# A change to a kernel

A Trainium2 kernel in Tile. Each change is traced through the code before it is run; then its result is given, and at the end why.

## The inputs

From the reference program:

~~~python
kernel_name = 'mk_sandwich_d1_jaxref_r4_da72ca'
_drawn_inputs = setup_inputs
def setup_inputs(seed: int=0):
    np.random.seed(seed)
    _w = jnp.asarray
    def _L0_attn_setup():
        import jax, jax.numpy as jnp
        import numpy as np
        DIM = 256
        DIM_HEAD = 64
        HEADS = DIM // DIM_HEAD
        B, N = (2, 512)
        LN_EPS = 1e-05
        RMS_EPS = 1e-08
        def _rmsnorm(x, gamma):
            d = x.shape[-1]
            norm = jnp.linalg.norm(x, axis=-1, keepdims=True) * d ** (-0.5)
            return x / jnp.maximum(norm, RMS_EPS) * gamma
        def _layernorm(x, gamma, beta):
            mu = jnp.mean(x, axis=-1, keepdims=True)
            var = jnp.var(x, axis=-1, keepdims=True)
            return (x - mu) * jax.lax.rsqrt(var + LN_EPS) * gamma + beta
        key = jax.random.key(seed)
        ks = jax.random.split(key, 8)
        s = DIM ** (-0.5)
        return {'x': jax.random.normal(ks[0], (B, N, DIM), dtype=jnp.float32), 'ln_gamma': jnp.ones((DIM,), jnp.float32), 'ln_beta': jnp.zeros((DIM,), jnp.float32), 'q_gamma': jnp.ones((DIM_HEAD,), jnp.float32), 'k_gamma': jnp.ones((DIM_HEAD,), jnp.float32), 'w_q': jax.random.normal(ks[1], (DIM, DIM), jnp.float32) * s, 'w_k': jax.random.normal(ks[2], (DIM, DIM), jnp.float32) * s, 'w_v': jax.random.normal(ks[3], (DIM, DIM), jnp.float32) * s, 'w_o': jax.random.normal(ks[4], (DIM, DIM), jnp.float32) * s, 'b_o': jnp.zeros((DIM,), jnp.float32)}
    _L0_attn_in = _L0_attn_setup()
    def _L0_ffn_setup():
        import jax, jax.numpy as jnp
        import numpy as np
        B, S, H, E = (2, 2048, 256, 8)
        SCALE = 0.5
        key = jax.random.key(seed)
        k1, k2 = jax.random.split(key)
        x = jax.random.normal(k1, (B, S, H), dtype=jnp.float32)
        gate_w = jax.random.normal(k2, (E, H), dtype=jnp.float32) * 0.02
        coeff = SCALE * (1.0 + 0.05 * jnp.arange(E, dtype=jnp.float32))
        expert_w = coeff[:, None, None] * jnp.eye(H, dtype=jnp.float32)
        return {'x': x, 'gate_w': gate_w, 'expert_w': expert_w}
    _L0_ffn_in = _L0_ffn_setup()
    _d = {'L0_attn_x': _L0_attn_in['x'], 'L0_attn_ln_gamma': _L0_attn_in['ln_gamma'], 'L0_attn_ln_beta': _L0_attn_in['ln_beta'], 'L0_attn_q_gamma': _L0_attn_in['q_gamma'], 'L0_attn_k_gamma': _L0_attn_in['k_gamma'], 'L0_attn_w_q': _L0_attn_in['w_q'], 'L0_attn_w_k': _L0_attn_in['w_k'], 'L0_attn_w_v': _L0_attn_in['w_v'], 'L0_attn_w_o': _L0_attn_in['w_o'], 'L0_attn_b_o': _L0_attn_in['b_o'], 'L0_ffn_gate_w': _L0_ffn_in['gate_w'], 'L0_ffn_expert_w': _L0_ffn_in['expert_w']}
    _x0 = _d['L0_attn_x']
    _d['L0_attn_x'] = jax.random.normal(jax.random.fold_in(jax.random.key(seed), 1), (2, 2048, 256), dtype=_x0.dtype)
    del _x0
    return _d
def setup_inputs(seed=0):
    import zlib
    import numpy as np
    out = dict(_drawn_inputs(seed))
    spreads = {'L0_attn_ln_gamma': (1.0, 0.2),
     'L0_attn_ln_beta': (0.0, 0.1),
     'L0_attn_q_gamma': (1.0, 0.2),
     'L0_attn_k_gamma': (1.0, 0.2),
     'L0_attn_b_o': (0.0, 0.1)}
    factors = {}
    for name, (base, spread) in spreads.items():
        noise = np.random.default_rng([zlib.crc32(name.encode()), seed]).standard_normal(out[name].shape)
        drawn = base * np.exp(spread * noise) if base else spread * noise
        out[name] = jnp.asarray(drawn.astype(out[name].dtype))
    for name, factor in factors.items():
        out[name] = (out[name] * factor).astype(out[name].dtype)
    return out
~~~

## The kernel

This version passes the check below. Parts that the changes do not touch are left out, as marked.

~~~python
from contextlib import ExitStack
import concourse.bass as bass
import concourse.tile as tile
from concourse import mybir
from concourse.masks import make_identity, make_upper_triangular
from concourse._compat import with_exitstack
F32 = mybir.dt.float32
I32 = mybir.dt.int32
U32 = mybir.dt.uint32
AF = mybir.ActivationFunctionType
ALU = mybir.AluOpType
AX = mybir.AxisListType
LN_EPS = 1e-5
RMS_EPS = 1e-8
GAMMA_MAX = 5.0
@with_exitstack
def kernel_body(
    ctx: ExitStack,
    tc: tile.TileContext,
    x: bass.AP,
    ln_gamma: bass.AP,
    ln_beta: bass.AP,
# ... lines 23 to 32 left out
):
    nc = tc.nc
    P = 128
    B, N, D = x.shape
    E = gate_w.shape[0]
    DH = q_gamma.shape[0]
    H = D // DH
    NCH = D // P
    NT = N // P
    NTT = B * NT
    KB = 512
    NKB = N // KB
    QT4 = KB // P
    XG = 4
    HP = P // DH
    const = ctx.enter_context(tc.tile_pool(name="const", bufs=1))
    store = ctx.enter_context(tc.tile_pool(name="store", bufs=1))
    x_f = x.rearrange("b n d -> (b n) d")
    out_f = out.rearrange("b n d -> (b n) d")
    xs = {}
    def load_x(g, pool, tag="xg", bufs=2):
        if pool:
            xs[g] = pool.tile([P, XG, D], F32, tag=tag, name=f"x{g}", bufs=bufs)
        else:
            xs[g] = xs[g - 2]
        nc.sync.dma_start(
            out=xs[g],
            in_=x_f[g * XG * P : (g + 1) * XG * P, :].rearrange("(c p) d -> p c d", p=P),
        )
    def x_tile(t):
        return xs[t // XG][:, t % XG, :]
    gq_all = const.tile([P, DH], F32, tag="gq_all", name="gq_all")
    gk_all = const.tile([P, DH], F32, tag="gk_all", name="gk_all")
# ... lines 66 to 68 left out
    def load_raw(raw, src, name, eng=nc.scalar):
        w = raw.tile([P, NCH, D], F32, tag="wraw", name=name)
        eng.dma_start(out=w, in_=src.rearrange("(c p) i -> p c i", p=P))
        return w
    g_ln = const.tile([P, NCH], F32, tag="g_ln", name="g_ln")
    b_ln = const.tile([P, NCH], F32, tag="b_ln", name="b_ln")
# ... lines 75 to 78 left out
    raw = early.enter_context(tc.tile_pool(name="raw_w", bufs=2))
    wq_raw = load_raw(raw, w_q, "wq_raw")
    wk_raw = load_raw(raw, w_k, "wk_raw")
    ident = const.tile([P, P], F32, tag="ident", name="ident")
    make_identity(nc, ident)
    eps = const.tile([P, 1], F32, tag="eps", name="eps")
    nc.gpsimd.memset(eps, LN_EPS)
    mhalf = const.tile([P, 2 * H], F32, tag="mhalf", name="mhalf")
    nc.gpsimd.memset(mhalf, -0.5)
    ones = const.tile([P, 1], F32, tag="ones", name="ones")
    nc.gpsimd.memset(ones, 1.0)
    eidx = const.tile([P, E], F32, tag="eidx", name="eidx")
    for e in range(E):
        nc.gpsimd.memset(eidx[:, e : e + 1], float(e - E))
    g_q = const.tile([P, 1], F32, tag="g_q", name="g_q")
    g_k = const.tile([P, 1], F32, tag="g_k", name="g_k")
# ... lines 95 to 97 left out
    bo = const.tile([P, D], F32, tag="bo", name="bo")
    nc.gpsimd.dma_start(out=bo, in_=b_o.partition_broadcast(P))
    gate_raw = const.tile([E, D], F32, tag="gate_raw", name="gate_raw")
    nc.gpsimd.dma_start(out=gate_raw, in_=gate_w)
    gqk = const.tile([P, DH], F32, tag="gqk", name="gqk")
    nc.vector.tensor_tensor(gqk, gq_all, gk_all, ALU.mult)
    gqk2 = const.tile([P, DH], F32, tag="gqk2", name="gqk2")
    nc.vector.tensor_tensor(gqk2, gqk, gqk, ALU.mult)
    gmx2 = const.tile([P, 1], F32, tag="gmx2", name="gmx2")
    nc.vector.tensor_reduce(gmx2, gqk2, AX.X, ALU.max)
    bounded = const.tile([P, 1], I32, tag="bounded", name="bounded")
    nc.vector.tensor_scalar(bounded, gmx2, GAMMA_MAX**2, None, ALU.is_le)
    bound = const.tile([P, 1], F32, tag="bound", name="bound")
    nc.scalar.activation(bound, gmx2, AF.Sqrt, scale=float(DH))
    nbound = const.tile([P, 1], F32, tag="nbound", name="nbound")
    nc.vector.tensor_scalar(nbound, bound, -1.0, None, ALU.mult)
    wqkT = const.tile([P, NCH, 2, D], F32, tag="wqkT", name="wqkT")
    wvT = const.tile([P, NCH, D], F32, tag="wvT", name="wvT")
    woT = const.tile([P, NCH, D], F32, tag="woT", name="woT")
    gateT = const.tile([P, NCH, E], F32, tag="gateT", name="gateT")
    def turn_weight(w, pt, dst):
        for ic in range(NCH):
            for oc in range(NCH):
                nc.tensor.transpose(
                    pt[:, ic * NCH + oc, :], w[:, oc, ic * P : (ic + 1) * P], ident
                )
        nc.vector.tensor_copy(dst, pt.rearrange("p (i o) c -> p i (o c)", i=NCH))
    psum_w = early.enter_context(
        tc.tile_pool(name="psum_w", bufs=2, space=bass.MemoryType.PSUM)
    )
    for i, (w, name) in enumerate(((wq_raw, "pt_wq"), (wk_raw, "pt_wk"))):
        pt = psum_w.tile([P, KB // P, P], F32, tag="ps_w", name=name)
        turn_weight(w, pt, wqkT[:, :, i, :])
    early.close()
    def turn_gate(pt):
        for ic in range(NCH):
            nc.tensor.transpose(
                pt[:, ic, :E], gate_raw[:, ic * P : (ic + 1) * P], ident[:E, :E]
            )
        nc.vector.tensor_copy(gateT, pt[:, :NCH, :E])
    def choose(small, pg, t, pick=None):
        top = small.tile([P, 1], F32, tag="top", name=f"top{t}")
        nc.vector.tensor_reduce(top, pg, AX.X, ALU.max)
        tied = small.tile([P, E], F32, tag="tied", name=f"tied{t}")
        nc.vector.scalar_tensor_tensor(tied, pg, top, eidx, ALU.is_equal, ALU.mult)
        first = small.tile([P, 1], F32, tag="first", name=f"first{t}")
        nc.vector.tensor_reduce(first, tied, AX.X, ALU.min)
        if pick is None:
            pick = small.tile([P, E], F32, tag="pick", name=f"pick{t}")
        nc.vector.tensor_scalar(pick, eidx, first, None, ALU.is_equal)
        return pick
    def bounded_path():
        psum = path.enter_context(
            tc.tile_pool(name="psum_b", bufs=1, space=bass.MemoryType.PSUM)
        )
        raw = path.enter_context(tc.tile_pool(name="raw_b", bufs=2))
        wv_raw = load_raw(raw, w_v, "wv_raw", nc.sync)
        wo_raw = load_raw(raw, w_o, "wo_raw", nc.sync)
        small = path.enter_context(tc.tile_pool(name="small_b", bufs=8))
        kv = path.enter_context(tc.tile_pool(name="kv", bufs=2))
# ... lines 158 to 167 left out
        wk = path.enter_context(tc.tile_pool(name="wk", bufs=2))
        route = path.enter_context(tc.tile_pool(name="route", bufs=1))
        dram = path.enter_context(
            tc.tile_pool(name="dram", bufs=1, space=bass.MemoryType.DRAM)
        )
        weTd = dram.tile([E, P, NCH, D], F32, tag="weTd", name="weTd")
        g_q8 = route.tile([P, 1], F32, tag="g_q8", name="g_q8")
        before = route.tile([P, P], F32, tag="before", name="before")
        allones = route.tile([P, P], F32, tag="allones", name="allones")
        col = route.tile([P, P], F32, tag="col", name="col")
        col128 = route.tile([P, NT + E], F32, tag="col128", name="col128")
        token = route.tile([P, NT], F32, tag="token", name="token")
        def four(ps):
            return ps.rearrange("p (a c) -> p a c", c=P)
        def turn_values():
            turn_weight(wv_raw, four(ps_m("pt_wv")), wvT)
            yield
        def turn_rest():
            nc.gpsimd.tensor_scalar(g_q8, g_q, DH**-0.5, None, ALU.mult)
            yield
            turn_weight(wo_raw, four(ps_m("pt_wo")), woT)
            turn_gate(four(ps_m("pt_gate")))
            yield
        def tables():
            make_upper_triangular(nc, before, 1.0, diag=False)
            nc.gpsimd.memset(allones, 1.0)
            for r, step, per_partition in ((col, 1, 0), (col128, P, 0), (token, P, 1)):
                nc.gpsimd.iota(
                    r,
                    [[step, r.shape[-1]]],
                    base=0,
                    channel_multiplier=per_partition,
                    allow_small_or_imprecise_dtypes=True,
                )
            yield
        def ps_m(name):
            return psum.tile([P, KB], F32, tag="ps_m", name=name, bufs=3)
        def ps_s(name):
            return psum.tile([P, HP, KB], F32, tag="ps_s", name=name, bufs=2)
        def rsqrt(dst, src, scale, shift, op):
            n = src.shape[-1]
            t = small.tile([P, 2 * H], F32, tag="rs_t", name="rs_t")
            nc.vector.tensor_scalar(t[:, :n], src, scale, shift, ALU.mult, op)
            nc.gpsimd.tensor_tensor(dst, t[:, :n], mhalf[:, :n], ALU.pow)
        def moments(src, name):
            st = small.tile([P, nc.vector.BN_STATS_DIM], F32, tag="st", name=f"st_{name}")
            nc.vector.bn_stats(st, src)
            mv = small.tile([P, nc.vector.BN_AGGR_DIM], F32, tag="mv", name=f"mv_{name}")
            nc.vector.bn_aggr(mv, st)
            rs = small.tile([P, 1], F32, tag="rs", name=f"rs_{name}")
            return mv, rs
        def norm(src, name, shift=None):
            mv, rs = moments(src, name)
            if shift is None:
                shift = small.tile([P, 1], F32, tag="shift", name=f"shift_{name}")
            if attending:
                rsqrt(rs, mv[:, 1:2], 1.0, LN_EPS, ALU.add)
                nc.gpsimd.tensor_scalar(shift, mv[:, 0:1], rs, -1.0, ALU.mult, ALU.mult)
            else:
                sd = small.tile([P, 1], F32, tag="sd", name=f"sd_{name}")
                nc.scalar.activation(sd, mv[:, 1:2], AF.Sqrt, bias=eps)
                nc.vector.reciprocal(rs, sd)
                nc.vector.tensor_scalar(shift, mv[:, 0:1], rs, -1.0, ALU.mult, ALU.mult)
            return rs, shift
        class Batch:
            def __init__(self, b):
                self.b = b
                self.QT = [None] * NKB
                self.done = set()
                self.KT = kv.tile([P, NCH, N], F32, tag="KT", name=f"KT{b}")
                self.V = kv.tile([P, NT, D], F32, tag="V", name=f"V{b}")
        def project(bt, t):
# ... lines 240 to 244 left out
            xn = wk.tile([P, D], F32, tag="xn", name=f"xn_{n}")
            nc.vector.tensor_scalar(xn, src, mv[:, 0:1], rs, ALU.subtract, ALU.mult)
            yield
            pt = ps_m(f"pt_x{n}")
            for c in range(NCH):
                nc.tensor.transpose(
                    pt[:, c * P : (c + 1) * P], xn[:, c * P : (c + 1) * P], ident
                )
            xnT = wk.tile([P, NCH, P], F32, tag="xnT", name=f"xnT_{n}")
            for c in range(NCH):
                nc.scalar.activation(
                    xnT[:, c, :],
                    pt[:, c * P : (c + 1) * P],
                    AF.Identity,
                    bias=b_ln[:, c : c + 1],
                    scale=g_ln[:, c : c + 1],
                )
            yield
            pqk = ps_m(f"pqk{n}")
            for c in range(NCH):
                nc.tensor.matmul(
                    pqk,
                    xnT[:, c, :],
# ... lines 268 to 270 left out
                )
            pv = ps_m(f"pv{n}")
            for c in range(NCH):
                nc.tensor.matmul(
                    pv[:, :D],
                    xnT[:, c, :],
# ... lines 277 to 280 left out
            qk = wk.tile([P, 2 * D], F32, tag="qk", name=f"qk_{n}", bufs=4)
            nc.scalar.copy(qk, pqk)
            nc.scalar.copy(bt.V[:, t, :], pv[:, :D])
            sq = wk.tile([P, 2 * D], F32, tag="sq", name=f"sq_{n}", bufs=1)
            nc.scalar.activation(sq, qk, AF.Square)
            yield
            ss = small.tile([P, 2 * H], F32, tag="ss", name=f"ss_{n}")
# ... lines 288 to 290 left out
            rn = small.tile([P, 2 * H], F32, tag="rn", name=f"rn_{n}")
# ... lines 292 to 294 left out
            nc.vector.tensor_tensor(
                qk3, qk3, rn.unsqueeze(2).to_broadcast([P, 2 * H, DH]), ALU.mult
            )
            yield
            pt = ps_m(f"pt_qk{n}")
            for c in range(2 * NCH):
                nc.tensor.transpose(
                    pt[:, c * P : (c + 1) * P], qk[:, c * P : (c + 1) * P], ident
                )
            cols = bass.ts(t, P)
            qb, j = divmod(t, QT4)
            if bt.QT[qb] is None:
                bt.QT[qb] = kv.tile([P, NCH, KB], F32, tag="QT", name=f"QT{n}", bufs=NKB + 1)
            pt3 = pt.rearrange("p (c n) -> p c n", n=P)
            qt = bt.QT[qb][:, :, bass.ts(j, P)]
            nc.scalar.activation(
                bt.KT[:, :, cols], pt3[:, NCH : 2 * NCH, :], AF.Copy, scale=g_k
            )
            if bt.b == 0:
                nc.vector.tensor_scalar(qt, pt3[:, :NCH, :], g_q8, None, ALU.mult)
            else:
                nc.scalar.activation(qt, pt3[:, :NCH, :], AF.Copy, scale=g_q8)
            bt.done.add(t)
            yield
        def expert_weights(e):
            w = load_raw(raw, expert_w[e], f"we_raw{e}")
            yield
            yield
            wt = raw.tile([P, NCH, D], F32, tag="wraw", name=f"weT{e}")
            turn_weight(w, four(ps_m(f"pt_we{e}")), wt)
            nc.sync.dma_start(out=weTd[e], in_=wt)
            yield
        weD = None
        ring = None
        ring_free = [True] * (NT // NCH)
        def load_experts():
            nonlocal weD, ring
            ring = kv.tile([P, NT, D], F32, tag="V", name="ring")
            weD = kv.tile([P, NCH, E, D], F32, tag="KT", name="weD")
            for e in range(E):
                nc.sync.dma_start(out=weD[:, :, e, :], in_=weTd[e])
            yield
        class Group:
            def __init__(self, name, n):
                self.name, self.T, self.S, self.met = name, n, n + E - 1, 0
                self.picks = route.tile([P, n, E], F32, tag=f"picks{name}", name=f"picks{name}")
                self.pos = route.tile([P, n], U32, tag=f"pos{name}", name=f"pos{name}")
                self.src = route.tile([P, self.S], U32, tag=f"src{name}", name=f"src{name}")
                self.exp = route.tile([P, self.S], I32, tag=f"exp{name}", name=f"exp{name}")
                self.away = route.tile([P, n], F32, tag=f"away{name}", name=f"away{name}")
                rows = dict(x2=n * P, x2n=n * P, fn=self.S * P)
                for k, v in rows.items():
                    setattr(self, k, dram.tile([v, D], F32, tag=k + name, name=k + name))
        def order(gr):
            T, S, n = gr.T, gr.S, gr.name
            ps = ps_m(f"rank{n}")
            picks = gr.picks.rearrange("p t e -> p (t e)")
            nc.tensor.matmul(ps[:, : T * E], before, picks, start=True, stop=True)
            nc.tensor.matmul(ps[:, P : P + T * E], allones, picks, start=True, stop=True)
            rank = ps[:, : T * E].rearrange("p (t e) -> p t e", e=E)
            count = ps[:, P : P + T * E].rearrange("p (t e) -> p t e", e=E)
            def te(name):
                return wk.tile([P, NT, E], F32, tag="te", name=f"{name}{n}", bufs=3)[:, :T, :]
            upto = te("count")
            nc.vector.tensor_copy(upto, count)
            k = 1
            while k < T:
                more = te(f"upto{k}_")
                nc.vector.tensor_copy(more[:, :k, :], upto[:, :k, :])
# ... lines 364 to 368 left out
            over = wk.tile([P, E, NT], F32, tag="over", name=f"over{n}", bufs=1)[:, :, :T]
# ... lines 370 to 375 left out
            tiles = small.tile([P, E], F32, tag="tiles", name=f"tiles{n}")
# ... lines 377 to 379 left out
            while k < E:
                more = small.tile([P, E], F32, tag="tiles", name=f"end{k}_{n}")
# ... lines 382 to 385 left out
            start = small.tile([P, E], F32, tag="start", name=f"start{n}")
# ... lines 387 to 390 left out
            nc.vector.scalar_tensor_tensor(
                w, start.unsqueeze(1).to_broadcast([P, T, E]), float(P), w, ALU.mult, ALU.add
            )
            nc.vector.tensor_tensor(w, w, gr.picks, ALU.mult)
            pos = small.tile([P, NT], F32, tag="pos", name=f"posf{n}", bufs=1)[:, :T]
            nc.vector.tensor_reduce(pos, w, AX.X, ALU.add)
            nc.vector.tensor_copy(gr.pos, pos)
            yield
            sl = wk.tile([P, NT + E, E - 1], F32, tag="over", name=f"sl{n}", bufs=1)[:, :S, :]
# ... lines 400 to 405 left out
            exp = small.tile([P, NT + E], F32, tag="exp", name=f"expf{n}", bufs=1)[:, :S]
            nc.vector.tensor_reduce(exp, sl, AX.X, ALU.add)
            nc.vector.tensor_copy(gr.exp, exp)
            ge = wk.tile([P, NT, NT + E], F32, tag="ge", name=f"ge{n}", bufs=1)[:, :T, : S + 1]
# ... lines 410 to 415 left out
            tile_1 = small.tile([P, NT], F32, tag="t1", name=f"t1{n}", bufs=1)[:, :T]
            nc.vector.tensor_reduce(tile_1, ge, AX.X, ALU.add)
            row = small.tile([P, NT], F32, tag="row", name=f"row{n}", bufs=1)[:, :T]
            nc.vector.tensor_scalar(row, tile_1, -float(P), float(P), ALU.mult, ALU.add)
            nc.vector.tensor_tensor(row, row, pos, ALU.add)
            ids = wk.tile([P, NT, NT + E], F32, tag="ids", name=f"ids{n}", bufs=1)[:, :T, :S]
            nc.vector.tensor_tensor(ids, ge[:, :, :S], ge[:, :, 1:], ALU.subtract)
            nc.vector.tensor_tensor(
                ids, ids, token[:, :T].unsqueeze(2).to_broadcast([P, T, S]), ALU.mult
            )
            inrow = []
            for t in range(0, T, QT4):
                eq = wk.tile([P, 2 * D], F32, tag="qk", name=f"inrow{n}_{t}", bufs=4)
# ... lines 429 to 436 left out
            yield
            ps = ps_m(f"src{n}")
            for t in range(T):
                nc.tensor.matmul(
                    ps[:, :S],
                    inrow[t // QT4][:, t % QT4, :],
# ... lines 443 to 448 left out
            for j in range(S):
                at += 0.5 if at >= len(steps) // PAIR + lead else 1
                queue.append((at, early(places(gr, j))))
            for t in range(T):
                at += 0.5 if at >= len(steps) // PAIR + lead else 1
                queue.append((at + 4, early(collect(gr, t))))
            queue.sort(key=lambda q: q[0])
            yield
        def places(gr, j):
            n = f"{gr.name}{j}"
            xg = wk.tile([P, D], F32, tag="xgath", name=f"xg{n}", bufs=7)
            nc.gpsimd.indirect_dma_start(
                out=xg,
                out_offset=None,
                in_=gr.x2n[:, :],
                in_offset=bass.IndirectOffsetOnAxis(ap=gr.src[:, j : j + 1], axis=0),
                bounds_check=gr.T * P - 1,
# ... lines 466 to 476 left out
            w = ring[:, slot * NCH : (slot + 1) * NCH, :]
            nc.sync.dma_start(
                out=w, in_=weTd[bass.ds(e, 1)].rearrange("e p c d -> p (e c) d")
            )
            yield
            if attending:
                yield
            pt = ps_m(f"pt_g{n}")
            for c in range(NCH):
                nc.tensor.transpose(
                    pt[:, c * P : (c + 1) * P], xg[:, c * P : (c + 1) * P], ident
                )
            xT = wk.tile([P, NCH, P], F32, tag="xT", name=f"xT{n}", bufs=5)
            nc.scalar.copy(xT, pt[:, :D].rearrange("p (c n) -> p c n", n=P))
            yield
            pe = ps_m(f"pe{n}")
            for c in range(NCH):
                nc.tensor.matmul(
                    pe[:, :D], xT[:, c, :], w[:, c, :], start=(c == 0), stop=(c == NCH - 1)
                )
            ring_free[slot] = True
            f = wk.tile([P, D], F32, tag="fl", name=f"f{n}", bufs=5)
            nc.vector.tensor_tensor(f, pe[:, :D], xg, ALU.add)
            scale, shift = norm(f, f"f{n}")
            yield
            fn = wk.tile([P, D], F32, tag="fn", name=f"fn{n}")
            nc.scalar.activation(fn, f, AF.Identity, bias=shift, scale=scale)
            nc.sync.dma_start(out=gr.fn[j * P : (j + 1) * P, :], in_=fn)
            yield
        def collect(gr, t):
            n = f"{gr.name}{t}"
            rows = slice(t * P, (t + 1) * P)
            fn = wk.tile([P, D], F32, tag="fg", name=f"fg{n}")
            nc.gpsimd.indirect_dma_start(
                out=fn,
                out_offset=None,
                in_=gr.fn[:, :],
                in_offset=bass.IndirectOffsetOnAxis(ap=gr.pos[:, t : t + 1], axis=0),
                bounds_check=gr.S * P - 1,
                oob_is_err=False,
            )
            x2 = wk.tile([P, D], F32, tag="xr", name=f"x2g{n}")
            nc.sync.dma_start(out=x2, in_=gr.x2[rows, :])
            yield
            yield
            o = wk.tile([P, D], F32, tag="o", name=f"og{n}")
            nc.vector.scalar_tensor_tensor(
                o, x2, gr.away[:, t : t + 1], fn, ALU.add, ALU.add
            )
            tt = gr.first + t
            nc.sync.dma_start(out=out_f[tt * P : (tt + 1) * P, :], in_=o)
            yield
        def tokens(bt, qb, j, oTs, rts, gr):
            tt = bt.b * NT + qb * QT4 + j
            pys = ps_s(f"py{tt}")
            for c in range(NCH):
                for r in range(HP):
                    rows = slice(r * DH, (r + 1) * DH)
                    nc.tensor.matmul(
                        pys[:, r, c * D : (c + 1) * D],
                        oTs[c][rows, bass.ts(j, P)],
                        woT[rows, c, :],
                        start=True,
                        stop=True,
                    )
            y = bo
            for c in range(NCH):
                for r in range(HP):
                    z = wk.tile([P, D], F32, tag="y", name=f"y{tt}_{c}_{r}", bufs=3)
                    nc.vector.scalar_tensor_tensor(
# ... lines 547 to 549 left out
                        y,
                        ALU.mult,
                        ALU.add,
                    )
                    y = z
            xr = wk.tile([P, D], F32, tag="xr", name=f"xr{tt}")
            nc.sync.dma_start(out=xr, in_=x_f[tt * P : (tt + 1) * P, :])
            if gr:
                away = gr.away[:, tt - gr.first : tt - gr.first + 1]
            else:
                away = small.tile([P, 1], F32, tag="away", name=f"away{tt}")
            scale, _ = norm(y, f"z{tt}", away)
            yield
            x2 = wk.tile([P, D], F32, tag="x2", name=f"x2_{tt}", bufs=4)
            nc.vector.scalar_tensor_tensor(x2, y, scale, xr, ALU.mult, ALU.add)
            scale, shift = norm(x2, f"y{tt}")
            yield
            x2n = wk.tile([P, D], F32, tag="x2n", name=f"x2n{tt}", bufs=3)
            nc.scalar.activation(x2n, x2, AF.Identity, bias=shift, scale=scale)
            if gr:
                rows = slice((tt - gr.first) * P, (tt - gr.first + 1) * P)
                nc.sync.dma_start(out=gr.x2[rows, :], in_=x2)
                nc.sync.dma_start(out=gr.x2n[rows, :], in_=x2n)
            yield
            pt = ps_m(f"pt_f{tt}")
            for c in range(NCH):
                nc.tensor.transpose(
                    pt[:, c * P : (c + 1) * P], x2n[:, c * P : (c + 1) * P], ident
                )
            xT = wk.tile([P, NCH, P], F32, tag="xT", name=f"xT{tt}", bufs=5)
            nc.scalar.copy(xT, pt[:, :D].rearrange("p (c n) -> p c n", n=P))
            yield
            pg = ps_m(f"pg{tt}")
            for c in range(NCH):
                nc.tensor.matmul(
                    pg[:, :E],
                    xT[:, c, :],
                    gateT[:, c, :],
                    start=(c == 0),
                    stop=(c == NCH - 1),
                )
            pick = choose(small, pg[:, :E], tt, gr and gr.picks[:, tt - gr.first, :])
            yield
            if gr:
# ... lines 594 to 598 left out
            f = x2n
            EB = KB // D
            for g in range(E // EB):
                pe = ps_m(f"pe{tt}_{g}")
                for c in range(NCH):
                    nc.tensor.matmul(
                        pe,
                        xT[:, c, :],
                        weD[:, c, g * EB : (g + 1) * EB, :].rearrange("p e d -> p (e d)"),
                        start=(c == 0),
                        stop=(c == NCH - 1),
                    )
                for i in range(EB):
                    e = g * EB + i
                    tag = ("f", 2) if e < E - 1 else ("fl", 5)
                    z = wk.tile([P, D], F32, tag=tag[0], name=f"f{tt}_{e}", bufs=tag[1])
                    nc.vector.scalar_tensor_tensor(
                        z,
                        pe[:, i * D : (i + 1) * D],
                        pick[:, e : e + 1],
                        f,
                        ALU.mult,
                        ALU.add,
                    )
                    f = z
            scale, shift = norm(f, f"f{tt}")
            both = small.tile([P, 1], F32, tag="both", name=f"both{tt}")
            nc.gpsimd.tensor_tensor(both, shift, away, ALU.add)
            yield
            o = wk.tile([P, D], F32, tag="o", name=f"o{tt}")
            nc.vector.scalar_tensor_tensor(o, f, scale, x2, ALU.mult, ALU.add)
            nc.vector.tensor_scalar(o, o, both, None, ALU.add)
            nc.sync.dma_start(out=out_f[tt * P : (tt + 1) * P, :], in_=o)
            yield
        queue, running = [], []
        def early(g):
            firsts.add(g)
            return g
        firsts, begun = set(), {}
        def between(now):
            new = []
            while queue and queue[0][0] <= now:
                new.append(queue.pop(0)[1])
                if new[-1] in firsts:
                    next(new[-1])
            old = running[:]
            running.extend(new)
            due = old + [g for g in new if g not in firsts]
            begun.update((g, now) for g in new)
            if now < NT + 4:
# ... lines 649 to 655 left out
        steps = [
            (b, qb, c, kc)
            for b in range(B)
            for qb in range(NKB)
            for c in range(NCH)
            for kc in range(NT)
        ]
        groups = []
        for name, first, n in (("A", 0, NT), ("B", NT, NT - QT4)):
            groups.append(Group(name, n))
            groups[-1].first = first
        queue.append((NT + NT * NKB + 4, load_experts()))
        queue.append((2, turn_values()))
        queue.append((3, turn_rest()))
        queue.append((NT + 4, tables()))
        PAIR = 2
        def fetch(g):
            load_x(g, None)
            yield
        def projected(t):
            return NT + 4 + 3 * t
        for t in range(NT):
            queue.append((projected(t), project(batches[1], t)))
        for g in range(2, NTT // XG):
            last = (g - 1) * XG - 1
            queue.append((last + 1 if last < NT else projected(last - NT) + 1, fetch(g)))
        for e in range(E):
            queue.append((NT + 2 * e, expert_weights(e)))
        queue.sort(key=lambda q: q[0])
        def ready(i):
            b, qb, c, kc = steps[i]
            return batches[b].done.issuperset({kc, *range(qb * QT4, (qb + 1) * QT4)})
        def scores(i):
            b, qb, c, kc = steps[i]
            bt = batches[b]
            s = ps_s(f"s{i}")
            for r in range(HP):
                rows = slice(r * DH, (r + 1) * DH)
                nc.tensor.matmul(
                    s[:, r, :],
                    bt.KT[rows, c, bass.ts(kc, P)],
                    bt.QT[qb][rows, c, :],
                    start=True,
                    stop=True,
                )
            p = wk.tile([P, HP, KB], F32, tag="p", name=f"p{i}", bufs=5)
            nc.scalar.activation(p, s, AF.Exp, bias=nbound)
            return p
        def block_sums(i, acc, rt):
            sm = ps_m(f"sm{i}")
            for r in range(HP):
                for j in range(QT4):
                    nc.tensor.matmul(
                        sm[:, r * QT4 + j : r * QT4 + j + 1],
                        acc[:, r, bass.ts(j, P)],
# ... lines 711 to 713 left out
                    )
            nc.vector.reciprocal(rt, sm[:, : HP * QT4])
            yield
        def add(i, p):
            nonlocal acc, first
            kc = steps[i][3]
            if kc == 0:
                first = p
            elif kc == 1:
                acc = wk.tile([P, HP, KB], F32, tag="acc", name=f"acc{i}", bufs=2)
                nc.vector.tensor_tensor(acc, first, p, ALU.add)
            else:
                nc.vector.tensor_tensor(acc, acc, p, ALU.add)
        def weigh(i, p):
            nonlocal po
            b, qb, c, kc = steps[i]
            if kc == 0:
                po = psum.tile([P, KB], F32, tag="ps_o", name=f"po{i}", bufs=1)
            for r in range(HP):
                h = c * HP + r
                nc.tensor.matmul(
                    po[r * DH : (r + 1) * DH, :],
                    batches[b].V[:, kc, h * DH : (h + 1) * DH],
# ... lines 737 to 739 left out
                )
        po = acc = first = None
        oTs, rts = [], []
        attending = True
        now = lead = 0
        while not all(ready(i) for i in range(PAIR)):
            between(now)
            now += 1
        held = [scores(i) for i in range(PAIR)]
        for g in range(len(steps) // PAIR):
            mine = range(g * PAIR, (g + 1) * PAIR)
            then = [i + PAIR for i in mine if i + PAIR < len(steps)]
            while not all(ready(i) for i in then):
                between(now)
                now += 1
            lead = now - g
            ahead = [scores(i) for i in then]
            for i, p in zip(mine, held):
                add(i, p)
# ... lines 759 to 764 left out
            if kc == NT - 1:
                oT = wk.tile([P, KB], F32, tag="oT", name=f"oT{g}", bufs=4)
                nc.scalar.copy(oT, po)
                rt = small.tile([P, HP * QT4], F32, tag="rt", name=f"rt{g}")
# ... lines 769 to 771 left out
                if c == NCH - 1:
                    tt = b * NT + qb * QT4
                    gr = next((g for g in groups if g.first <= tt < g.first + g.T), None)
                    last = gr and tt + QT4 == gr.first + gr.T
                    gap = 2 if last else 4 if then else 1
                    for j in range(QT4):
                        queue.append(
                            (now + 1 + gap * j, tokens(batches[b], qb, j, oTs, rts, gr))
                        )
                    oTs, rts = [], []
                queue.sort(key=lambda q: q[0])
        attending = False
        while queue or running:
            between(now)
            now += 1
    def general_path():
        psum = path.enter_context(
            tc.tile_pool(name="psum_g", bufs=1, space=bass.MemoryType.PSUM)
        )
        raw = path.enter_context(tc.tile_pool(name="raw_g", bufs=2))
        small = path.enter_context(tc.tile_pool(name="small_g", bufs=4))
        gst = path.enter_context(tc.tile_pool(name="gst", bufs=1))
        weT = gst.tile([P, NCH, E, D], F32, tag="weT", name="weT")
# ... lines 795 to 797 left out
        def ps_s(name):
            return psum.tile([P, KB], F32, tag="ps_s", name=name, bufs=5)
        def ps_t(name):
            return psum.tile([P, KB // P, P], F32, tag="ps_t", name=name, bufs=2)
        def ps_o(name):
            return psum.tile([P, DH], F32, tag="ps_o", name=name, bufs=1)
# ... lines 804 to 806 left out
        def norm_scalars(src, name):
            st = small.tile([P, nc.vector.BN_STATS_DIM], F32, tag="st", name=f"st_{name}")
            nc.vector.bn_stats(st, src)
            mv = small.tile([P, nc.vector.BN_AGGR_DIM], F32, tag="mv", name=f"mv_{name}")
            nc.vector.bn_aggr(mv, st)
            sd = small.tile([P, 1], F32, tag="sd", name=f"sd_{name}")
            nc.scalar.activation(sd, mv[:, 1:2], AF.Sqrt, bias=eps)
            rs = small.tile([P, 1], F32, tag="rsd", name=f"rsd_{name}")
            nc.vector.reciprocal(rs, sd)
            return mv[:, 0:1], rs
        def layernorm(dst, src, name):
            mean, rs = norm_scalars(src, name)
            nc.vector.tensor_scalar(dst, src, mean, rs, ALU.subtract, ALU.mult)
        ys = [gst.tile([P, D], F32, tag=f"y{t}", name=f"y{t}") for t in range(NTT)]
        with ExitStack() as attn_ctx:
            kv = attn_ctx.enter_context(tc.tile_pool(name="kv", bufs=1))
            wk = attn_ctx.enter_context(tc.tile_pool(name="wk", bufs=2))
            def project(b):
                QT = kv.tile([P, NCH, N], F32, tag="QT", name=f"QT{b}")
                KT = kv.tile([P, NCH, N], F32, tag="KT", name=f"KT{b}")
                V = kv.tile([P, NT, D], F32, tag="V", name=f"V{b}")
                xns, qkns = {}, {}
                def norms(t):
                    n = f"{b}_{t}"
                    x1 = wk.tile([P, D], F32, tag="x1", name=f"x1_{n}")
                    layernorm(x1, x_tile(b * NT + t), f"a{n}")
                    xn = wk.tile([P, D], F32, tag="xn", name=f"xn_{n}")
                    layernorm(xn, x1, f"b{n}")
                    xns[t] = xn
                def products(t):
                    n = f"{b}_{t}"
                    xn = xns.pop(t)
                    pt = ps_t(f"pt_x{n}")
                    for c in range(NCH):
                        nc.tensor.transpose(pt[:, c, :], xn[:, c * P : (c + 1) * P], ident)
                    xnT = wk.tile([P, NCH, P], F32, tag="xnT", name=f"xnT_{n}")
                    for c in range(NCH):
                        nc.scalar.activation(
                            xnT[:, c, :],
                            pt[:, c, :],
                            AF.Identity,
                            bias=b_ln[:, c : c + 1],
                            scale=g_ln[:, c : c + 1],
                        )
                    pqk = ps_s(f"pqk{n}")
                    for c in range(NCH):
                        nc.tensor.matmul(
                            pqk,
                            xnT[:, c, :],
# ... lines 856 to 858 left out
                        )
                    pv = ps_s(f"pv{n}")
                    for c in range(NCH):
                        nc.tensor.matmul(
                            pv[:, :D],
                            xnT[:, c, :],
# ... lines 865 to 869 left out
                    sq = wk.tile([P, 2 * D], F32, tag="sq", name=f"sq_{n}", bufs=1)
                    nc.scalar.activation(sq, pqk, AF.Square)
                    ss = small.tile([P, 2 * H], F32, tag="ss", name=f"ss_{n}")
# ... lines 873 to 875 left out
                    sc = small.tile([P, 2 * H], F32, tag="sc", name=f"sc_{n}")
                    nc.vector.tensor_scalar(
                        sc, ss, 1.0 / DH, RMS_EPS * RMS_EPS, ALU.mult, ALU.max
                    )
                    nr = small.tile([P, 2 * H], F32, tag="nr", name=f"nr_{n}")
                    nc.scalar.activation(nr, sc, AF.Sqrt)
                    rn = small.tile([P, 2 * H], F32, tag="rn", name=f"rn_{n}")
                    nc.vector.reciprocal(rn, nr)
                    qkn = wk.tile([P, 2 * D], F32, tag="qkn", name=f"qkn_{n}")
# ... lines 885 to 919 left out
            def attend(b, QT, KT, V):
                osbs = {}
                def scores(qt, h):
# ... lines 923 to 926 left out
                    mx4 = small.tile([P, NKB], F32, tag="mx4", name=f"mx4_{n}")
# ... lines 928 to 938 left out
                    nmx = small.tile([P, 1], F32, tag="nmx", name=f"nmx_{n}")
                    nc.vector.tensor_reduce(nmx, mx4, AX.X, ALU.max, negate=True)
                    p = wk.tile([P, N], F32, tag="p", name=f"p_{n}")
                    sum4 = small.tile([P, NKB], F32, tag="sum4", name=f"sum4_{n}")
# ... lines 943 to 951 left out
                def values(qt, h, p, sum4):
                    n = f"{b}_{qt}_{h}"
                    G = KB // P
                    pT = wk.tile([P, NT, P], F32, tag="pT", name=f"pT_{n}", bufs=1)
                    po = ps_o(f"po{n}")
                    def weigh(g):
                        for j in range(G):
                            kc = g * G + j
                            nc.tensor.matmul(
                                po,
                                pT[:, kc, :],
                                V[:, kc, h * DH : (h + 1) * DH],
                                start=(kc == 0),
                                stop=(kc == NT - 1),
                            )
# ... lines 967 to 977 left out
                    tot = small.tile([P, 1], F32, tag="tot", name=f"tot_{n}")
                    nc.vector.tensor_reduce(tot, sum4, AX.X, ALU.add)
                    rt = small.tile([P, 1], F32, tag="rt", name=f"rt_{n}")
                    nc.vector.reciprocal(rt, tot)
                    if h == 0:
                        osbs[qt] = wk.tile([P, D], F32, tag="osb", name=f"osb_{b}_{qt}")
# ... lines 984 to 986 left out
                def project_out(qt):
# ... lines 988 to 992 left out
                    oT = wk.tile([P, NCH, P], F32, tag="oT", name=f"oT_{n}")
# ... lines 994 to 1015 left out
        ffn = path.enter_context(tc.tile_pool(name="ffn", bufs=3))
        x2s, x2ns, banks, picks, fs = {}, {}, {}, {}, {}
        def residual(t):
            zn = ffn.tile([P, D], F32, tag="zn", name=f"zn{t}")
            layernorm(zn, ys[t], f"z{t}")
            x2 = ffn.tile([P, D], F32, tag="x2", name=f"x2_{t}", bufs=5)
            nc.gpsimd.tensor_tensor(x2, x_tile(t), zn, ALU.add)
            x2n = ffn.tile([P, D], F32, tag="x2n", name=f"x2n{t}")
            layernorm(x2n, x2, f"y{t}")
            x2s[t], x2ns[t] = x2, x2n
        def experts(t):
# ... lines 1027 to 1029 left out
            xT = ffn.tile([P, NCH, P], F32, tag="xT", name=f"xT{t}")
# ... lines 1031 to 1037 left out
            EB = KB // D
# ... lines 1039 to 1050 left out
        def combine(t):
            f = x2ns.pop(t)
            pick = picks.pop(t)
            EB = KB // D
            for e in range(E):
                g = ffn.tile([P, D], F32, tag="f", name=f"f{t}_{e}", bufs=4)
# ... lines 1057 to 1067 left out
        def finish(t):
            fn = ffn.tile([P, D], F32, tag="fn", name=f"fn{t}")
            layernorm(fn, fs.pop(t), f"f{t}")
            o = ffn.tile([P, D], F32, tag="o", name=f"o{t}")
            nc.gpsimd.tensor_tensor(o, x2s.pop(t), fn, ALU.add)
            nc.sync.dma_start(out=out_f[t * P : (t + 1) * P, :], in_=o)
# ... lines 1074 to 1087 left out
_INS = [
# ... lines 1089 to 1101 left out
_OUTS = [((2, 2048, 256), "float32")]
def kernel(**inputs):
# ... lines 1104 to 1110 left out
    for name in _INS:
        a = _np.ascontiguousarray(inputs[name])
        arrays[f"in_{name}_dram"] = a
        args.append(nc.dram_tensor(f"in_{name}_dram", a.shape, _mybir.dt.from_np(a.dtype), kind="ExternalInput").ap())
    for i, (shape, dtype) in enumerate(_OUTS):
        dt = _mybir.dt.from_np(_np.dtype(dtype))
        args.append(nc.dram_tensor(f"out_{i}_dram", shape, dt, kind="ExternalOutput").ap())
# ... lines 1118 to 1123 left out
~~~

## The check

Each version is built for the chip and then run in the instruction-level simulator with its race detector on. The run must end, and the outputs must be finite and agree with the reference within bounds. A version can fail by a data race, a semaphore race, a deadlock, NaN or inf, wrong values, a read of memory that it has not written, or a refusal by the build. The simulator fills memory that was never written with NaN and refuses most reads of bytes that still belong to an earlier tile. Tile gives a tile its slot at its first write; tiles of one tag take their slots in the order in which the code first writes them, while other ready work may be reordered; a deadlock over slots is found when the kernel is built. The race detector takes semaphore waits and drains, with what follows from them, as order. Queue order serves between TensorE's matmuls and transposes, except in the row-tile case below; on another engine it does not order a compute instruction's write after an earlier compute instruction's read, whatever the distance. It also counts as data races, when nothing orders them, two engines on one PSUM bank and 32-partition quadrant, reads included; two matmuls from different row tiles of one tiling mode into one bank and quadrant; and two Pool instructions in which different Q7 cores both read or both write the same 16 partitions, the cores being counted from each operand's start partition. A wait on an engine's compute instruction covers its earlier compute instructions. Most reads of SBUF or PSUM bytes last written under another tensor's name are refused, padding included.

## Change 1, to the kernel above

~~~diff
--- before.py
+++ after.py
@@ -337,6 +337,7 @@
         class Group:
             def __init__(self, name, n):
                 self.name, self.T, self.S, self.met = name, n, n + E - 1, 0
+                self.left = self.S
                 self.picks = route.tile([P, n, E], F32, tag=f"picks{name}", name=f"picks{name}")
                 self.pos = route.tile([P, n], U32, tag=f"pos{name}", name=f"pos{name}")
                 self.src = route.tile([P, self.S], U32, tag=f"src{name}", name=f"src{name}")
@@ -486,7 +487,7 @@
                 nc.tensor.transpose(
                     pt[:, c * P : (c + 1) * P], xg[:, c * P : (c + 1) * P], ident
                 )
-            xT = wk.tile([P, NCH, P], F32, tag="xT", name=f"xT{n}", bufs=5)
+            xT = wk.tile([P, NCH, P], F32, tag="xT", name=f"xT{n}", bufs=4)
             nc.scalar.copy(xT, pt[:, :D].rearrange("p (c n) -> p c n", n=P))
             yield
             pe = ps_m(f"pe{n}")
@@ -495,33 +496,38 @@
                     pe[:, :D], xT[:, c, :], w[:, c, :], start=(c == 0), stop=(c == NCH - 1)
                 )
             ring_free[slot] = True
-            f = wk.tile([P, D], F32, tag="fl", name=f"f{n}", bufs=5)
+            gr.left -= 1
+            f = wk.tile([P, D], F32, tag="fl", name=f"f{n}", bufs=6)
             nc.vector.tensor_tensor(f, pe[:, :D], xg, ALU.add)
             scale, shift = norm(f, f"f{n}")
             yield
-            fn = wk.tile([P, D], F32, tag="fn", name=f"fn{n}")
-            nc.scalar.activation(fn, f, AF.Identity, bias=shift, scale=scale)
-            nc.sync.dma_start(out=gr.fn[j * P : (j + 1) * P, :], in_=fn)
-            yield
+            nc.scalar.activation(f, f, AF.Identity, bias=shift, scale=scale)
+            nc.sync.dma_start(out=gr.fn[j * P : (j + 1) * P, :], in_=f)
+            yield
+        free = []
         def collect(gr, t):
             n = f"{gr.name}{t}"
-            rows = slice(t * P, (t + 1) * P)
-            fn = wk.tile([P, D], F32, tag="fg", name=f"fg{n}")
+            if attending:
+                z = wk.tile([P, 2 * D], F32, tag="fg", name=f"fg{n}")
+            else:
+                if not free:
+                    qt = kv.tile([P, NCH, KB], F32, tag="QT", name=f"fg{n}", bufs=NKB + 1)
+                    free.extend(qt[:, c, :] for c in range(NCH))
+                z = free.pop(0)
+            o, x2 = z[:, :D], z[:, D:]
             nc.gpsimd.indirect_dma_start(
-                out=fn,
+                out=o,
                 out_offset=None,
                 in_=gr.fn[:, :],
                 in_offset=bass.IndirectOffsetOnAxis(ap=gr.pos[:, t : t + 1], axis=0),
                 bounds_check=gr.S * P - 1,
                 oob_is_err=False,
             )
-            x2 = wk.tile([P, D], F32, tag="xr", name=f"x2g{n}")
-            nc.sync.dma_start(out=x2, in_=gr.x2[rows, :])
-            yield
-            yield
-            o = wk.tile([P, D], F32, tag="o", name=f"og{n}")
+            nc.sync.dma_start(out=x2, in_=gr.x2[t * P : (t + 1) * P, :])
+            yield
+            yield
             nc.vector.scalar_tensor_tensor(
-                o, x2, gr.away[:, t : t + 1], fn, ALU.add, ALU.add
+                o, x2, gr.away[:, t : t + 1], o, ALU.add, ALU.add
             )
             tt = gr.first + t
             nc.sync.dma_start(out=out_f[tt * P : (tt + 1) * P, :], in_=o)
@@ -564,7 +570,11 @@
             nc.vector.scalar_tensor_tensor(x2, y, scale, xr, ALU.mult, ALU.add)
             scale, shift = norm(x2, f"y{tt}")
             yield
-            x2n = wk.tile([P, D], F32, tag="x2n", name=f"x2n{tt}", bufs=3)
+            if gr:
+                x2n = wk.tile([P, D], F32, tag="x2n", name=f"x2n{tt}")
+            else:
+                kept = wk.tile([P, HP, KB], F32, tag="p", name=f"kept{tt}", bufs=5)
+                x2n, last = kept[:, 0, :D], kept[:, 0, D:]
             nc.scalar.activation(x2n, x2, AF.Identity, bias=shift, scale=scale)
             if gr:
                 rows = slice((tt - gr.first) * P, (tt - gr.first + 1) * P)
@@ -576,7 +586,10 @@
                 nc.tensor.transpose(
                     pt[:, c * P : (c + 1) * P], x2n[:, c * P : (c + 1) * P], ident
                 )
-            xT = wk.tile([P, NCH, P], F32, tag="xT", name=f"xT{tt}", bufs=5)
+            if gr:
+                xT = wk.tile([P, NCH, P], F32, tag="xT", name=f"xT{tt}", bufs=4)
+            else:
+                xT = kept[:, 1, :D].rearrange("p (c n) -> p c n", n=P)
             nc.scalar.copy(xT, pt[:, :D].rearrange("p (c n) -> p c n", n=P))
             yield
             pg = ps_m(f"pg{tt}")
@@ -596,39 +609,41 @@
                     queue.append((now, order(gr)))
                     queue.sort(key=lambda q: q[0])
                 return
+            while any(gr.left for gr in groups):
+                yield
             f = x2n
             EB = KB // D
-            for g in range(E // EB):
-                pe = ps_m(f"pe{tt}_{g}")
-                for c in range(NCH):
-                    nc.tensor.matmul(
-                        pe,
-                        xT[:, c, :],
-                        weD[:, c, g * EB : (g + 1) * EB, :].rearrange("p e d -> p (e d)"),
-                        start=(c == 0),
-                        stop=(c == NCH - 1),
-                    )
-                for i in range(EB):
-                    e = g * EB + i
-                    tag = ("f", 2) if e < E - 1 else ("fl", 5)
-                    z = wk.tile([P, D], F32, tag=tag[0], name=f"f{tt}_{e}", bufs=tag[1])
-                    nc.vector.scalar_tensor_tensor(
-                        z,
-                        pe[:, i * D : (i + 1) * D],
-                        pick[:, e : e + 1],
-                        f,
-                        ALU.mult,
-                        ALU.add,
-                    )
-                    f = z
+            for e in range(E):
+                if e % (HP * EB) == 0:
+                    if e:
+                        yield
+                    pes = ps_s(f"pe{tt}_{e}").rearrange("p r (e d) -> p r e d", d=D)
+                    for r in range(HP):
+                        for c in range(NCH):
+                            nc.tensor.matmul(
+                                pes[:, r].rearrange("p e d -> p (e d)"),
+                                xT[:, c, :],
+                                weD[:, c, e + r * EB : e + (r + 1) * EB, :].rearrange(
+                                    "p e d -> p (e d)"
+                                ),
+                                start=(c == 0),
+                                stop=(c == NCH - 1),
+                            )
+                z = last
+                if e < E - 1:
+                    z = wk.tile([P, D], F32, tag="f", name=f"f{tt}_{e}")
+                nc.vector.scalar_tensor_tensor(
+                    z, pes[:, e // EB % HP, e % EB, :], pick[:, e : e + 1], f, ALU.mult, ALU.add
+                )
+                f = z
             scale, shift = norm(f, f"f{tt}")
             both = small.tile([P, 1], F32, tag="both", name=f"both{tt}")
             nc.gpsimd.tensor_tensor(both, shift, away, ALU.add)
             yield
-            o = wk.tile([P, D], F32, tag="o", name=f"o{tt}")
-            nc.vector.scalar_tensor_tensor(o, f, scale, x2, ALU.mult, ALU.add)
-            nc.vector.tensor_scalar(o, o, both, None, ALU.add)
-            nc.sync.dma_start(out=out_f[tt * P : (tt + 1) * P, :], in_=o)
+            nc.scalar.activation(f, f, AF.Identity, bias=both, scale=scale)
+            yield
+            nc.vector.tensor_tensor(f, f, x2, ALU.add)
+            nc.sync.dma_start(out=out_f[tt * P : (tt + 1) * P, :], in_=f)
             yield
         queue, running = [], []
         def early(g):
@@ -773,7 +788,7 @@
                     tt = b * NT + qb * QT4
                     gr = next((g for g in groups if g.first <= tt < g.first + g.T), None)
                     last = gr and tt + QT4 == gr.first + gr.T
-                    gap = 2 if last else 4 if then else 1
+                    gap = 1 if last else 4 if then else 1
                     for j in range(QT4):
                         queue.append(
                             (now + 1 + gap * j, tokens(batches[b], qb, j, oTs, rts, gr))
~~~

### Trace

**Step 1, inventory in diff order.**
- `Group.left = self.S`: a Python counter, 23 for A (16 + 7) and 19 for B (12 + 7).
- `places`: `xT` goes from 5 to 4 bufs and `fl` from 5 to 6. `gr.left -= 1` follows the matmuls. Tag `fn` is gone, and the activation and store work in place on `f`.
- `collect`: one [P, 512] tile of tag `fg` while attending, otherwise halves of a `QT` tile. The halves are `o` and `x2`, and the add writes over `o`.
- `tokens`, x2n: 2 bufs for grouped tiles. Otherwise it is part of `kept`, tag `p`, 5 bufs, which also holds `last` and `xT`.
- `tokens`, experts: a wait loop on `gr.left`, PSUM moved to `ps_s`, a `yield` at e = 4, and tag `f` at the default 2 bufs.
- `tokens`, tail: an in-place activation with bias `both`, a yield, an add of `x2`, and a store from `f`.
- `gap`: 1 instead of 2 for the last block of a group.

**Step 2, places.** Is the in-place activation legal? ScalarE reads and writes the same SBUF tile at the same elements, after `norm` has read it on VectorE. The store then reads `f`, and Tile tracks all three accesses. The residual `xg` is read earlier, by `tensor_tensor(f, pe[:, :D], xg, ALU.add)`. This closes.

**Step 3, collect.** `z` is 512 floats, so `z[:, :D]` and `z[:, D:]` are 256 each. `qt[:, c, :]` is also KB = 512 floats. Two DMAs write both halves under the tile's own name before the add reads them. One `QT` tile serves two collects and five slots exist. Collects are queued at most two per step and end about two steps later, so about three or four tiles are live. A collect does not depend on a later collect. This closes.

**Step 4, kept tiles.** `gr` is None only for tt = 28..31, because group B covers 16..27. That makes four tiles of tag `p` against five slots, traced after the last `scores`. The remaining probabilities are released by `add` and `weigh`, which do not need `kept`. Row 0 holds `x2n` and `last`, and row 1 holds `xT` in its first 256 floats. `last` is written at e = 7 before `norm` reads it. This closes.

**Step 5, PSUM indices.** `ps_s` is [P, 2, 512]. For e = 0, r = 0 takes experts 0:2 and r = 1 takes 2:4. For e = 4 the slices are 4:6 and 6:8. The reads `pes[:, e // EB % HP, e % EB, :]` give (0,0), (0,1), (1,0), (1,1), which match. Each r is one 2 KiB bank with its own start flag. This closes.

**Step 6, space.** Per partition, `fn` gives back 2 KiB, `o` 2, `x2n` 1 and `xT` 1. `fg` takes 2 more and `fl` 1 more. The pool shrinks.

**Step 7, the `f` slots for one token.** Slots A and B. e0 writes A and e1 writes B (reads A). e2 writes A (reads B) and e3 writes B (reads A). Then comes `yield`. f3 in B is still needed, since e4 reads it while writing a new `f` tile. So one token carries one live `f` slot across the yield.

**Step 8, can two tokens be in their first half together?** Staggered by one step they cannot: if `running` is served in its own order, T28 does e4..e7 before T29 does e0..e3. The loop `while any(gr.left for gr in groups): yield` can remove that stagger, so the step numbers matter. Let L be the lead.
- Block qb = 2 of batch 1 ends at step index 223, so g = 111. Its tokens start at 113+L to 116+L (gap 1).
- T27 reaches the `order` enqueue on its sixth call, about 121+L.
- `order` starts at 122+L and enqueues places on its fourth call, about 125+L.
- There are 19 places, one per step up to 128+L and then two per step. The last starts near 137+L, and its matmul with `gr.left -= 1` comes at least two calls later, at 139+L or after.
- The last block ends at g = 127. With `gap` = 1, T28..T31 start at 129+L to 132+L and reach the while loop at 134+L to 137+L.

The initial `at` and parts of `between` and `places` are left out. Even with `at` starting three steps earlier, B's last decrement falls near 137+L, after T28 and T29 are both waiting. Extra yields only make it later.

**Step 9, the release.** All four tokens test the same counters. The last place joined `running` after them, so its decrement is seen by all four on the next `between`. The traced order is then T28 e0..e3, T29 e0..e3, T30 e0..e3, T31 e0..e3, and then T28 e4 and on.

**Step 10, slots in that order.** T28's f3 holds B. T29's f0 takes A. T29's f1 reads A, so it needs a new slot while A is live, and B must be freed. B is freed by T28's e4, which reads f3. T28's e4 writes its own new `f` tile, and first writes of one tag go in code order, so it stands behind T29's f1. T29's f1 waits for T28's e4, and T28's e4 waits for T29's f1. Reordering other ready work does not help, since both are of tag `f`.

**Step 11, would the former code have hit this?** There a token ran all eight experts without a yield, so no `f` tile crossed to another token's turn. The cycle comes from the new yield together with the common wait.

**Step 12, tail.** `both` is written by GpSimd from `shift` and `away`, then read as the activation bias. (f·scale + both) + x2 equals the former sum up to rounding. This closes.

**Step 13, forecast.** The only fault found is the slot cycle on tag `f` (2 bufs) among the last four tokens. It holds on every schedule once two of them are released together, which the step counts show with margin. A deadlock over slots is met at build, before any value or race. The reservation is the unprinted part of `between`.

Verdict before the run: it deadlocks (chance of passing: 7 in 100).

### Result

The version deadlocked.

~~~text
DeadlockException: Deadlock detected!
Tile f29_1_7520 (needed by I-7521, InstTensorScalarPtr from kernel.py::635) is waiting for a slot of tag 'f' of pool 'wk' (bufs=2); all of that tag's slots are held by f28_3_7511, f29_0_7518.
Tile pe31_0_7539 (needed by I-7540, InstMatmult from kernel.py::623) is waiting for a slot of tag 'ps_s' of pool 'psum_b' (bufs=2); all of that tag's slots are held by pe29_0_7513, pe30_0_7526.
If the tiles on a line above must be live at the same time, raise bufs= for their tag or give some of them another tag.
  line 1133, in kernel: with _tile.TileContext(nc) as tc:
~~~

## Trying a fix

Step 10 found this cycle: `f28_3` and `f29_0` hold both `f` slots while `f29_1` waits. The `ps_s` line is its consequence: `pe29_0`, `pe30_0` await those adds, blocking `pe31_0`. A repair must carry no `f` tile over the yield; `last` is idle then and needs no space.

~~~diff
--- before.py
+++ after.py
@@ -631,5 +631,5 @@
                             )
                 z = last
-                if e < E - 1:
+                if (e + 1) % (HP * EB):
                     z = wk.tile([P, D], F32, tag="f", name=f"f{tt}_{e}")
                 nc.vector.scalar_tensor_tensor(
~~~

Experts 3 and 7 now write `last`, private to each token's `kept`, so every `f` tile is consumed before a yield and two slots serve three writes per half. The `ps_s` tiles also empty before their yield. Expert 7 overwrites `last` only after expert 4 read it, ordered by the chain through experts 5 and 6. No space is added. What remains is a later fault hidden by the deadlock, perhaps in the in-place stores or the `QT` halves, which looks unlikely. Chance of passing: 87 in 100.

The patched version passed the check.

The run confirms that the patched version builds without the deadlock, ends and agrees with the reference; it was not run on a chip. The patch cures the fault for the check: `last` carries the partial sum over the yield. It gives up no part of the change and leaves `bufs` alone. That a repair must carry no `f` tile over the yield was too strict: the message also offers a larger `bufs=`, and with enough slots the tiles could cross it; that was not tried. The in-place stores and `QT` halves, which the forecast doubted, passed with the rest; no run tested them alone.

## Why change 1 failed

Step 10 has the cause. The rule that decides it is Tile's: tiles of one tag take their slots in the order in which the code first writes them. A slot held over a `yield` may therefore depend, for its release, on a later tile of the same tag only where the remaining slots suffice for that tile and for all tiles of the tag that come before it. Here one slot remained, and `f29_1` needed a second one before `f28_4` had its turn. Before the change no `f` tile crossed a yield. A carrier outside the tag is one cure, and `last` is such a carrier.

On a chip. The build stops while the instructions are being ordered, so no program exists and nothing reaches a chip.

The trace in hindsight. The forecast was right: the build stopped on tag `f`, with the holders that steps 7 and 10 derive. Steps 8 and 9 rested on left-out parts of `between`, `order` and `places`. The numbers in the message fit them: 7511, 7513, 7518, 7526 and 7539 rise from tile 28's first half through tiles 29, 30 and 31, as step 9 orders them. Step 10 followed tag `f` alone and did not mention `ps_s`, where tile 28's second PSUM tile also stands behind tile 31's first. The patched version frees both queues.

To carry over. When a `yield` is put inside a chain of tiles that share one tag, count the slots each generator holds across it, then interleave all generators that can stand at it at once, as when one condition releases them together. Check whether the instruction that frees a held slot needs a later tile of that tag, by its own write or through what it waits for, and whether the slots that remain suffice until that tile's turn.
